# Filler matmuls on the tensor engine around the Gram products of the closing tiles

A Trainium2 kernel in raw Bass, reviewed for correctness before it was run.

## The reference

~~~python
import numpy as np
import jax
import jax.numpy as jnp
def _softmax(x, axis=-1):
    return jax.nn.softmax(x, axis=axis)
def _gelu(x):
    return jax.nn.gelu(x, approximate=True)
def _silu(x):
    return jax.nn.silu(x)
def _sigmoid(x):
    return jax.nn.sigmoid(x)
def _layernorm(x, axis=-1, eps=1e-05):
    m = jnp.mean(x, axis=axis, keepdims=True)
    v = jnp.var(x, axis=axis, keepdims=True)
    return (x - m) / jnp.sqrt(v + eps)
def _scatter_add(tgt, idx, src, axis=0):
    return tgt.at[idx].add(src)
def _segment_sum(src, seg, n):
    return jax.ops.segment_sum(src, seg, n)
kernel_name = 'mk_dlrm_tower_d1_rec_r8_124cbe'
def setup_inputs(seed: int=0):
    np.random.seed(seed)
    _w = jnp.asarray
    def _rec_inputs():
        import jax
        import jax.numpy as jnp
        _tk = jax.random.key(seed)
        dense_ctx = jax.random.normal(jax.random.fold_in(_tk, 190), (2048, 16), jnp.float32)
        ids = jnp.stack([jax.random.randint(jax.random.fold_in(_tk, 200 + f), (2048,), 0, v, jnp.int32) for f, v in enumerate([125000, 1000, 125000, 1000, 125000, 1000, 1000, 1000, 1250, 125000, 125000, 1250, 12500, 125000, 1000, 125000, 1250, 1000, 125000, 1250, 1000, 125000, 1000, 1250, 125000, 1250, 12500, 12500, 12500, 1000, 1250, 125000, 125000, 1000, 12500, 1250, 1000, 1250, 1000, 125000, 1000, 125000, 1250, 1250, 1000, 12500, 12500, 1250, 1000, 1250])], axis=1)
        tbl_0 = 0.05 * jax.random.normal(jax.random.fold_in(_tk, 500 + 0), (125000, 16), jnp.float32)
        tbl_1 = 0.05 * jax.random.normal(jax.random.fold_in(_tk, 500 + 1), (1000, 16), jnp.float32)
        tbl_2 = 0.05 * jax.random.normal(jax.random.fold_in(_tk, 500 + 2), (125000, 16), jnp.float32)
        tbl_3 = 0.05 * jax.random.normal(jax.random.fold_in(_tk, 500 + 3), (1000, 16), jnp.float32)
        tbl_4 = 0.05 * jax.random.normal(jax.random.fold_in(_tk, 500 + 4), (125000, 16), jnp.float32)
        tbl_5 = 0.05 * jax.random.normal(jax.random.fold_in(_tk, 500 + 5), (1000, 16), jnp.float32)
        tbl_6 = 0.05 * jax.random.normal(jax.random.fold_in(_tk, 500 + 6), (1000, 16), jnp.float32)
        tbl_7 = 0.05 * jax.random.normal(jax.random.fold_in(_tk, 500 + 7), (1000, 16), jnp.float32)
        tbl_8 = 0.05 * jax.random.normal(jax.random.fold_in(_tk, 500 + 8), (1250, 16), jnp.float32)
        tbl_9 = 0.05 * jax.random.normal(jax.random.fold_in(_tk, 500 + 9), (125000, 16), jnp.float32)
        tbl_10 = 0.05 * jax.random.normal(jax.random.fold_in(_tk, 500 + 10), (125000, 16), jnp.float32)
        tbl_11 = 0.05 * jax.random.normal(jax.random.fold_in(_tk, 500 + 11), (1250, 16), jnp.float32)
        tbl_12 = 0.05 * jax.random.normal(jax.random.fold_in(_tk, 500 + 12), (12500, 16), jnp.float32)
        tbl_13 = 0.05 * jax.random.normal(jax.random.fold_in(_tk, 500 + 13), (125000, 16), jnp.float32)
        tbl_14 = 0.05 * jax.random.normal(jax.random.fold_in(_tk, 500 + 14), (1000, 16), jnp.float32)
        tbl_15 = 0.05 * jax.random.normal(jax.random.fold_in(_tk, 500 + 15), (125000, 16), jnp.float32)
        tbl_16 = 0.05 * jax.random.normal(jax.random.fold_in(_tk, 500 + 16), (1250, 16), jnp.float32)
        tbl_17 = 0.05 * jax.random.normal(jax.random.fold_in(_tk, 500 + 17), (1000, 16), jnp.float32)
        tbl_18 = 0.05 * jax.random.normal(jax.random.fold_in(_tk, 500 + 18), (125000, 16), jnp.float32)
        tbl_19 = 0.05 * jax.random.normal(jax.random.fold_in(_tk, 500 + 19), (1250, 16), jnp.float32)
        tbl_20 = 0.05 * jax.random.normal(jax.random.fold_in(_tk, 500 + 20), (1000, 16), jnp.float32)
        tbl_21 = 0.05 * jax.random.normal(jax.random.fold_in(_tk, 500 + 21), (125000, 16), jnp.float32)
        tbl_22 = 0.05 * jax.random.normal(jax.random.fold_in(_tk, 500 + 22), (1000, 16), jnp.float32)
        tbl_23 = 0.05 * jax.random.normal(jax.random.fold_in(_tk, 500 + 23), (1250, 16), jnp.float32)
        tbl_24 = 0.05 * jax.random.normal(jax.random.fold_in(_tk, 500 + 24), (125000, 16), jnp.float32)
        tbl_25 = 0.05 * jax.random.normal(jax.random.fold_in(_tk, 500 + 25), (1250, 16), jnp.float32)
        tbl_26 = 0.05 * jax.random.normal(jax.random.fold_in(_tk, 500 + 26), (12500, 16), jnp.float32)
        tbl_27 = 0.05 * jax.random.normal(jax.random.fold_in(_tk, 500 + 27), (12500, 16), jnp.float32)
        tbl_28 = 0.05 * jax.random.normal(jax.random.fold_in(_tk, 500 + 28), (12500, 16), jnp.float32)
        tbl_29 = 0.05 * jax.random.normal(jax.random.fold_in(_tk, 500 + 29), (1000, 16), jnp.float32)
        tbl_30 = 0.05 * jax.random.normal(jax.random.fold_in(_tk, 500 + 30), (1250, 16), jnp.float32)
        tbl_31 = 0.05 * jax.random.normal(jax.random.fold_in(_tk, 500 + 31), (125000, 16), jnp.float32)
        tbl_32 = 0.05 * jax.random.normal(jax.random.fold_in(_tk, 500 + 32), (125000, 16), jnp.float32)
        tbl_33 = 0.05 * jax.random.normal(jax.random.fold_in(_tk, 500 + 33), (1000, 16), jnp.float32)
        tbl_34 = 0.05 * jax.random.normal(jax.random.fold_in(_tk, 500 + 34), (12500, 16), jnp.float32)
        tbl_35 = 0.05 * jax.random.normal(jax.random.fold_in(_tk, 500 + 35), (1250, 16), jnp.float32)
        tbl_36 = 0.05 * jax.random.normal(jax.random.fold_in(_tk, 500 + 36), (1000, 16), jnp.float32)
        tbl_37 = 0.05 * jax.random.normal(jax.random.fold_in(_tk, 500 + 37), (1250, 16), jnp.float32)
        tbl_38 = 0.05 * jax.random.normal(jax.random.fold_in(_tk, 500 + 38), (1000, 16), jnp.float32)
        tbl_39 = 0.05 * jax.random.normal(jax.random.fold_in(_tk, 500 + 39), (125000, 16), jnp.float32)
        tbl_40 = 0.05 * jax.random.normal(jax.random.fold_in(_tk, 500 + 40), (1000, 16), jnp.float32)
        tbl_41 = 0.05 * jax.random.normal(jax.random.fold_in(_tk, 500 + 41), (125000, 16), jnp.float32)
        tbl_42 = 0.05 * jax.random.normal(jax.random.fold_in(_tk, 500 + 42), (1250, 16), jnp.float32)
        tbl_43 = 0.05 * jax.random.normal(jax.random.fold_in(_tk, 500 + 43), (1250, 16), jnp.float32)
        tbl_44 = 0.05 * jax.random.normal(jax.random.fold_in(_tk, 500 + 44), (1000, 16), jnp.float32)
        tbl_45 = 0.05 * jax.random.normal(jax.random.fold_in(_tk, 500 + 45), (12500, 16), jnp.float32)
        tbl_46 = 0.05 * jax.random.normal(jax.random.fold_in(_tk, 500 + 46), (12500, 16), jnp.float32)
        tbl_47 = 0.05 * jax.random.normal(jax.random.fold_in(_tk, 500 + 47), (1250, 16), jnp.float32)
        tbl_48 = 0.05 * jax.random.normal(jax.random.fold_in(_tk, 500 + 48), (1000, 16), jnp.float32)
        tbl_49 = 0.05 * jax.random.normal(jax.random.fold_in(_tk, 500 + 49), (1250, 16), jnp.float32)
        _rk = jax.random.fold_in(_tk, 7)
        W_top1 = 0.0283866 * jax.random.normal(jax.random.fold_in(_tk, 801), (1241, 512), jnp.float32)
        W_top2 = 0.0441942 * jax.random.normal(jax.random.fold_in(_tk, 802), (512, 256), jnp.float32)
        W_top3 = 0.0625 * jax.random.normal(jax.random.fold_in(_tk, 803), (256, 1), jnp.float32)
        b_top1 = jnp.zeros((512,), jnp.float32)
        b_top2 = jnp.zeros((256,), jnp.float32)
        return (dense_ctx, ids, tbl_0, tbl_1, tbl_2, tbl_3, tbl_4, tbl_5, tbl_6, tbl_7, tbl_8, tbl_9, tbl_10, tbl_11, tbl_12, tbl_13, tbl_14, tbl_15, tbl_16, tbl_17, tbl_18, tbl_19, tbl_20, tbl_21, tbl_22, tbl_23, tbl_24, tbl_25, tbl_26, tbl_27, tbl_28, tbl_29, tbl_30, tbl_31, tbl_32, tbl_33, tbl_34, tbl_35, tbl_36, tbl_37, tbl_38, tbl_39, tbl_40, tbl_41, tbl_42, tbl_43, tbl_44, tbl_45, tbl_46, tbl_47, tbl_48, tbl_49, W_top1, b_top1, W_top2, b_top2, W_top3)
    dense_ctx, ids, tbl_0, tbl_1, tbl_2, tbl_3, tbl_4, tbl_5, tbl_6, tbl_7, tbl_8, tbl_9, tbl_10, tbl_11, tbl_12, tbl_13, tbl_14, tbl_15, tbl_16, tbl_17, tbl_18, tbl_19, tbl_20, tbl_21, tbl_22, tbl_23, tbl_24, tbl_25, tbl_26, tbl_27, tbl_28, tbl_29, tbl_30, tbl_31, tbl_32, tbl_33, tbl_34, tbl_35, tbl_36, tbl_37, tbl_38, tbl_39, tbl_40, tbl_41, tbl_42, tbl_43, tbl_44, tbl_45, tbl_46, tbl_47, tbl_48, tbl_49, W_top1, b_top1, W_top2, b_top2, W_top3 = _rec_inputs()
    def _L0_rec_setup():
        import jax, jax.numpy as jnp
        import numpy as np
        _NUM_FIELDS = 50
        _I_IDX, _J_IDX = np.triu_indices(_NUM_FIELDS, k=1)
        key = jax.random.key(seed)
        x = jax.random.normal(key, (2048, _NUM_FIELDS, 16), dtype=jnp.float32)
        return {'x': x}
    _L0_rec_all = _L0_rec_setup()
    _L0_rec_in = {k: v for k, v in _L0_rec_all.items() if k in ()}
    del _L0_rec_all
    return {'dense_ctx': dense_ctx, 'ids': ids, 'tbl_0': tbl_0, 'tbl_1': tbl_1, 'tbl_2': tbl_2, 'tbl_3': tbl_3, 'tbl_4': tbl_4, 'tbl_5': tbl_5, 'tbl_6': tbl_6, 'tbl_7': tbl_7, 'tbl_8': tbl_8, 'tbl_9': tbl_9, 'tbl_10': tbl_10, 'tbl_11': tbl_11, 'tbl_12': tbl_12, 'tbl_13': tbl_13, 'tbl_14': tbl_14, 'tbl_15': tbl_15, 'tbl_16': tbl_16, 'tbl_17': tbl_17, 'tbl_18': tbl_18, 'tbl_19': tbl_19, 'tbl_20': tbl_20, 'tbl_21': tbl_21, 'tbl_22': tbl_22, 'tbl_23': tbl_23, 'tbl_24': tbl_24, 'tbl_25': tbl_25, 'tbl_26': tbl_26, 'tbl_27': tbl_27, 'tbl_28': tbl_28, 'tbl_29': tbl_29, 'tbl_30': tbl_30, 'tbl_31': tbl_31, 'tbl_32': tbl_32, 'tbl_33': tbl_33, 'tbl_34': tbl_34, 'tbl_35': tbl_35, 'tbl_36': tbl_36, 'tbl_37': tbl_37, 'tbl_38': tbl_38, 'tbl_39': tbl_39, 'tbl_40': tbl_40, 'tbl_41': tbl_41, 'tbl_42': tbl_42, 'tbl_43': tbl_43, 'tbl_44': tbl_44, 'tbl_45': tbl_45, 'tbl_46': tbl_46, 'tbl_47': tbl_47, 'tbl_48': tbl_48, 'tbl_49': tbl_49, 'W_top1': W_top1, 'b_top1': b_top1, 'W_top2': W_top2, 'b_top2': b_top2, 'W_top3': W_top3}
def reference(dense_ctx, ids, tbl_0, tbl_1, tbl_2, tbl_3, tbl_4, tbl_5, tbl_6, tbl_7, tbl_8, tbl_9, tbl_10, tbl_11, tbl_12, tbl_13, tbl_14, tbl_15, tbl_16, tbl_17, tbl_18, tbl_19, tbl_20, tbl_21, tbl_22, tbl_23, tbl_24, tbl_25, tbl_26, tbl_27, tbl_28, tbl_29, tbl_30, tbl_31, tbl_32, tbl_33, tbl_34, tbl_35, tbl_36, tbl_37, tbl_38, tbl_39, tbl_40, tbl_41, tbl_42, tbl_43, tbl_44, tbl_45, tbl_46, tbl_47, tbl_48, tbl_49, W_top1, b_top1, W_top2, b_top2, W_top3):
    import jax
    import jax.numpy as jnp
    def _L0_rec_ref(x):
        import jax, jax.numpy as jnp
        import numpy as np
        _NUM_FIELDS = 50
        _I_IDX, _J_IDX = np.triu_indices(_NUM_FIELDS, k=1)
        gram = jnp.einsum('bid,bjd->bij', x, x)
        return gram[:, _I_IDX, _J_IDX]
    e = jnp.stack([tbl_0[ids[:, 0]], tbl_1[ids[:, 1]], tbl_2[ids[:, 2]], tbl_3[ids[:, 3]], tbl_4[ids[:, 4]], tbl_5[ids[:, 5]], tbl_6[ids[:, 6]], tbl_7[ids[:, 7]], tbl_8[ids[:, 8]], tbl_9[ids[:, 9]], tbl_10[ids[:, 10]], tbl_11[ids[:, 11]], tbl_12[ids[:, 12]], tbl_13[ids[:, 13]], tbl_14[ids[:, 14]], tbl_15[ids[:, 15]], tbl_16[ids[:, 16]], tbl_17[ids[:, 17]], tbl_18[ids[:, 18]], tbl_19[ids[:, 19]], tbl_20[ids[:, 20]], tbl_21[ids[:, 21]], tbl_22[ids[:, 22]], tbl_23[ids[:, 23]], tbl_24[ids[:, 24]], tbl_25[ids[:, 25]], tbl_26[ids[:, 26]], tbl_27[ids[:, 27]], tbl_28[ids[:, 28]], tbl_29[ids[:, 29]], tbl_30[ids[:, 30]], tbl_31[ids[:, 31]], tbl_32[ids[:, 32]], tbl_33[ids[:, 33]], tbl_34[ids[:, 34]], tbl_35[ids[:, 35]], tbl_36[ids[:, 36]], tbl_37[ids[:, 37]], tbl_38[ids[:, 38]], tbl_39[ids[:, 39]], tbl_40[ids[:, 40]], tbl_41[ids[:, 41]], tbl_42[ids[:, 42]], tbl_43[ids[:, 43]], tbl_44[ids[:, 44]], tbl_45[ids[:, 45]], tbl_46[ids[:, 46]], tbl_47[ids[:, 47]], tbl_48[ids[:, 48]], tbl_49[ids[:, 49]]], axis=1)
    z = _L0_rec_ref(e)
    z = z.reshape(z.shape[0], -1)
    h = jnp.concatenate([z, dense_ctx], axis=1)
    h = jnp.maximum(h @ W_top1 + b_top1, 0.0)
    h = jnp.maximum(h @ W_top2 + b_top2, 0.0)
    y = h @ W_top3
    return y
_drawn_inputs = setup_inputs
def setup_inputs(seed=0):
    import zlib
    import numpy as np
    out = dict(_drawn_inputs(seed))
    spreads = {'b_top1': (0.0, 0.1), 'b_top2': (0.0, 0.1)}
    factors = {'tbl_0': 5.28,
     'tbl_1': 5.064,
     'tbl_2': 4.573,
     'tbl_3': 4.888,
     'tbl_4': 4.547,
     'tbl_5': 5.155,
     'tbl_6': 4.591,
     'tbl_7': 4.628,
     'tbl_8': 4.946,
     'tbl_9': 4.733,
     'tbl_10': 4.869,
     'tbl_11': 4.682,
     'tbl_12': 4.651,
     'tbl_13': 4.652,
     'tbl_14': 4.907,
     'tbl_15': 4.546,
     'tbl_16': 5.106,
     'tbl_17': 4.425,
     'tbl_18': 5.122,
     'tbl_19': 5.033,
     'tbl_20': 4.705,
     'tbl_21': 4.83,
     'tbl_22': 4.947,
     'tbl_23': 5.099,
     'tbl_24': 4.853,
     'tbl_25': 4.969,
     'tbl_26': 4.868,
     'tbl_27': 5.177,
     'tbl_28': 4.673,
     'tbl_29': 5.063,
     'tbl_30': 5.446,
     'tbl_31': 5.581,
     'tbl_32': 5.003,
     'tbl_33': 4.868,
     'tbl_34': 5.439,
     'tbl_35': 4.65,
     'tbl_36': 4.569,
     'tbl_37': 4.85,
     'tbl_38': 4.752,
     'tbl_39': 4.706,
     'tbl_40': 4.711,
     'tbl_41': 4.776,
     'tbl_42': 4.966,
     'tbl_43': 4.809,
     'tbl_44': 4.942,
     'tbl_45': 4.851,
     'tbl_46': 4.626,
     'tbl_47': 4.145,
     'tbl_48': 4.981,
     'tbl_49': 4.876}
    for name, (base, spread) in spreads.items():
        noise = np.random.default_rng([zlib.crc32(name.encode()), seed]).standard_normal(out[name].shape)
        drawn = base * np.exp(spread * noise) if base else spread * noise
        out[name] = jnp.asarray(drawn.astype(out[name].dtype))
    for name, factor in factors.items():
        out[name] = (out[name] * factor).astype(out[name].dtype)
    return out
~~~

## The kernel before

This version passed the check below.

Parts that the change does not touch are left out, as marked.

~~~python
from contextlib import ExitStack
import numpy as np
import concourse.bass as bass
from concourse import mybir
F32 = mybir.dt.float32
F16 = mybir.dt.float16
I32 = mybir.dt.int32
U32 = mybir.dt.uint32
ALU = mybir.AluOpType
ACT = mybir.ActivationFunctionType
B = 2048
DIM = 16
NF = 50
ND = 16
TILE = 128
TPC = 4
CHUNK = TILE * TPC
NCH = B // CHUNK
NTILES = B // TILE
Q = 4
SPQ = TILE // Q
TWO = 2
STEP = 64
COLS = TILE // TWO
EVACS = 4
SLOTS = SPQ // TWO // EVACS
SCALE = 16.0
ROWS = [125000, 1000, 125000, 1000, 125000, 1000, 1000, 1000, 1250, 125000, 125000, 1250, 12500,
        125000, 1000, 125000, 1250, 1000, 125000, 1250, 1000, 125000, 1000, 1250, 125000, 1250,
        12500, 12500, 12500, 1000, 1250, 125000, 125000, 1000, 12500, 1250, 1000, 1250, 1000,
        125000, 1000, 125000, 1250, 1250, 1000, 12500, 12500, 1250, 1000, 1250]
SMALL_SIZES = (1000, 1250)
MED_SIZE = 12500
SMALL = [f for size in SMALL_SIZES for f in range(NF) if ROWS[f] == size]
NM = 2
MED = [f for f in range(NF) if ROWS[f] == MED_SIZE][:NM]
REST = [f for f in range(NF) if f not in SMALL and f not in MED]
NS, NR = len(SMALL), len(REST)
GRP = 4
EVEN = NS - NS % GRP
FIELD = SMALL[:EVEN] + MED + SMALL[EVEN:] + REST
TP = 125
KS = [ROWS[f] // TP for f in SMALL]
KOFF = [sum(KS[:j]) for j in range(NS)]
KSUM = sum(KS)
KMAX = max(KS)
KM = MED_SIZE // TP
PR = 2
PRM = 4
MGRP = 2
NG = -(-NS // GRP)
NGM = NM // MGRP
TABLES = [range(q * GRP, min(NS, (q + 1) * GRP)) for q in range(NG)] + \
         [range(q * MGRP, (q + 1) * MGRP) for q in range(NGM)]
SLICES = [KS[q * GRP] // PR for q in range(NG)] + [KM // PRM] * NGM
SOFF = [sum(SLICES[:q]) for q in range(NG + NGM + 1)]
RING = 6
IDS_BUFS = 4
PICK_LAG = 6
assert all(KS[j] == PR * SLICES[j // GRP] for j in range(NS)) and len(MED) == NM
WSCALE = 64.0
ZSCALE = 16.0
JJ = NF // 2
JS = EVEN // 2
JM = NM // 2
WORDS = 2 * DIM
PICK_BITS = NS + 2 * NM
MED_HALF = MED_SIZE // PRM // 2
ST = 11
TOP = 5
PIECES = []
_p = 0
for _g in range(4):
    _r = ST * _g + TOP + 1
    PIECES.append((_r, NF - _r, ST * _g, ST, _p, 0))
    _p += NF - _r
TOP_P = _p
for _g in range(5):
    PIECES.append((ST * _g + 1, TOP, ST * _g, TOP, TOP_P + TOP * (_g // 2), TOP * (_g % 2)))
DENSE_P = TOP_P + 3 * TOP
DENSE_R = 2
DENSE_K = ND // DENSE_R
KP = DENSE_P + DENSE_R
NCOL = NF - 1
HID1, HID2 = 512, 256
N1, N2 = HID1 // 128, HID2 // 128
PLOADS = 4
W1_KS = [range(i * ST // (NG // 2), (i + 1) * ST // (NG // 2)) for i in range(NG // 2)]
PB = [sum(KS[:min(NS, i * GRP * NG // PLOADS)]) for i in range(PLOADS + 1)]
NGS = NG + NGM
SLICES_ALL = SOFF[NGS]
FIRST_SLICE = [SLICES_ALL * n for n in range(NCH + 1)]
FIRST_GROUP = [NGS * n for n in range(NCH + 1)]
ORDER = [(n, q) for n in range(NCH) for q in range(NGS)]
SLOT_AT = [-(-SLICES_ALL * t // TPC) for t in range(TPC + 1)]
GROUP_POS = 8
EARLY = 11
MIDDLE = 13
def slice_of(s):
    q = next(q for q in range(NG + NGM) if s < SOFF[q + 1])
    return q, s - SOFF[q]
def slices_at(t, g):
    lo, hi = SLOT_AT[t], SLOT_AT[t + 1]
    return range(lo + (hi - lo) * g // GROUP_POS, lo + (hi - lo) * (g + 1) // GROUP_POS)
def end_of(o):
    n, q = ORDER[o]
    return FIRST_SLICE[n] + SOFF[q + 1]
def half_slot_of_end(o):
    n, q = ORDER[o]
    if n == 0:
        return 0
    at = SOFF[q + 1] - 1
    t = next(t for t in range(TPC) if at < SLOT_AT[t + 1])
    late = 2 * (at - SLOT_AT[t]) >= SLOT_AT[t + 1] - SLOT_AT[t]
    return 2 * ((n - 1) * TPC + t) + late
LOADS_FIRST = FIRST_GROUP[1] + IDS_BUFS - NGM
LOADS_AT = [[o for o in range(LOADS_FIRST, len(ORDER)) if half_slot_of_end(o - IDS_BUFS) == h]
            for h in range(2 * NTILES)]
IDS_COLS = NCH * NS * CHUNK // 128
IDSM_ROWS = NCH * NM
IDSM_COLS = IDSM_ROWS * CHUNK // 128
MOVES = ((0, 1), (2, 3), (4, 5), (6, 7), (8,), (), (), ())
PIECE_INC = 16 * TWO * len(PIECES)
BIG_PIECES, CORNERS = PIECES[:6], PIECES[6:]
LAST = NTILES - 1
FINAL = (NCH - 1) * TPC
LAST_KS = (range(0, 6), range(6, ST))
LAST_J = (JS + JM, JS + JM + 5, JJ)
LAST_FIELDS = 2 * (LAST_J[1] - LAST_J[0]) - 1
HALVES = 2 * EVACS
FILL_FROM, FILL = 2, 2
def halves_of(T):
    return HALVES * (T - FINAL + 1)
FEED = 5
TURN_STEP, L2_STEP = 5, 7
L1_MM = ST * 3
ONE_K = ST - 1
L1_BETWEEN = 6
LAG = 3
AHEAD = 8
PACE = 3
PIECE_K = 4
MED_PIECE = KM // 4
def build(nc, small, med, big, ids_small, ids_med, ids_sample, ids_big, dense, w1, w2, b2, w3, y):
    ctx = ExitStack()
    with ctx:
        def sb(name, shape, dt):
            return ctx.enter_context(nc.sbuf_tensor(name, shape, dt))
        def sem(name):
            return ctx.enter_context(nc.semaphore(name))
        ids16_dram = nc.dram_tensor("ids16_dram", (NCH * NS, CHUNK), F16).ap()
        ids16m_dram = nc.dram_tensor("ids16m_dram", (IDSM_ROWS, CHUNK), F16).ap()
        parts = sb("parts", [128, KSUM, 2, DIM], F16)
        parts_med = sb("parts_med", [128, NM, KM * 2 * DIM], F16)
        w1_sb = sb("w1_sb", [128, ST, 2, HID1], F16)
        w2_sb = sb("w2_sb", [128, N1, HID2], F32)
        w3_sb = sb("w3_sb", [128, HID2], F32)
        b2_sb = sb("b2_sb", [128, HID2], F32)
        identity = sb("identity", [128, 128], F32)
        rows = sb("rows", [128, len(SMALL_SIZES), KMAX // PR], F32)
        rows_med = sb("rows_med", [128, KM // PRM], F32)
        odd = sb("odd", [128, 2, TPC, PICK_BITS], I32)
        ids_bc = sb("ids_bc", [128, IDS_BUFS, GRP, CHUNK], F16)
        onehot = sb("onehot", [128, RING, GRP, CHUNK], F16)
        looked = sb("looked", [128, NG, 2, TPC, 2, PR, WORDS], F16)
        looked_med = sb("looked_med", [128, NGM, MGRP, TPC, PRM, WORDS], F16)
        gidx = sb("gidx", [128, NTILES, NR], I32)
        emb = sb("emb", [128, TPC, NR, DIM], F32)
        split = sb("split", [128, TPC, JJ, 3, DIM, 2], F16)
        turned = sb("turned", [128, 2, SPQ, STEP], F16)
        turned2 = sb("turned2", [128, 2, SPQ, NF], F16)
        gram = sb("gram", [128, 2, NCOL * COLS], F32)
        z_both = sb("z_both", [128, 2, 2 * ST * TILE], F32)
        z = z_both[:, 0, :].rearrange("p (i a k b) -> p i a k b", i=2, a=TWO, b=COLS)
        z_parts = z_both[:, 1, :].bitcast(F16).rearrange("p (i s k b) -> p i s k b", i=2, s=2, b=TILE)
        h1 = sb("h1", [128, HID1], F32)
        h1_turned = sb("h1_turned", [128, N1, TILE], F32)
        y_row = h1[0:NTILES, 0:TILE]
        h2 = sb("h2", [128, HID2], F32)
        offsets = h2[:, 0:128]
        y_sb = sb("y_sb", [128, NTILES], F32)
        stage = gram[:, :, :].rearrange("p a n -> p (a n)")
        w1_f32 = z_both[:, :, :].rearrange("p a n -> p (a n)").rearrange("p (k n) -> p k n", n=HID1)
        small_f32 = stage[:, 0:KSUM * DIM].rearrange("p (k d) -> p k d", d=DIM)
        def staged(after, cols):
            return (stage[:, after:after + cols].bitcast(I32), stage[:, after + cols:after + 2 * cols].bitcast(I32),
                    stage[:, after + 2 * cols:after + 2 * cols + cols // 2].bitcast(F16))
        ids_i32, pair_i32, ids16 = staged(KSUM * DIM, IDS_COLS)
        idm_i32, quad_i32, idm16 = staged(KSUM * DIM + IDS_COLS * 5 // 2, IDSM_COLS)
        med_f32 = (parts_med[:, 1, :].bitcast(F32), gram[:, 0, 0:KM * DIM])
        def med_parts(m):
            return parts_med[:, m, :].rearrange("p (k s d) -> p k s d", s=2, d=DIM)
        gram_ps = ctx.enter_context(nc.psum_tensor("gram_ps", [128, Q, 512], F32))
        look_ps = ctx.enter_context(nc.psum_tensor("look_ps", [128, 2, 512], F32))
        start_banks = (look_ps, gram_ps[:, 0:2, :])
        hid_ps = ctx.enter_context(nc.psum_tensor("hid_ps", [128, HID1], F32))
        mid_ps = ctx.enter_context(nc.psum_tensor("mid_ps", [128, N1, TILE], F32))
        hid_last = gram_ps[:, 0, :]
        late_ps = look_ps[:, 0, 0:HID1 // 2].rearrange("p (n b) -> p n b", n=N1 // 2)
        out_ps = mid_ps[:, 0:N2, :].rearrange("p n b -> p (n b)")
        ids_in = sem("ids_in")
        sample_in = [sem(f"sample_in{i}") for i in range(2)]
        small_in = [sem(f"small_in{i}") for i in range(PLOADS)]
        med_in = [sem(f"med_in{i}") for i in range(NM)]
        pairs_made = sem("pairs_made")
        ids_cast = sem("ids_cast")
        ids_saved = sem("ids_saved")
        odd_made = sem("odd_made")
        weights_in = sem("weights_in")
        rows_made = sem("rows_made")
        hi_made = sem("hi_made")
        parts_ready = sem("parts_ready")
        med_hi = sem("med_hi")
        med_lo = sem("med_lo")
        gidx_first = sem("gidx_first")
        gidx_rest = sem("gidx_rest")
        gathered = [sem(f"gathered{t}") for t in range(TPC)]
        emb_read = sem("emb_read")
        ids_bc_in = [sem(f"ids_bc_in{i}") for i in range(IDS_BUFS)]
        onehot_ready = sem("onehot_ready")
        onehot_used = sem("onehot_used")
        looked_ready = sem("looked_ready")
        narrowed = sem("narrowed")
        picks_begun = sem("picks_begun")
        picked = sem("picked")
        moved = sem("moved")
        dve_step = sem("dve_step")
        turned_ready = sem("turned_ready")
        gram_done = sem("gram_done")
        gram_copied = sem("gram_copied")
        w1_hi = sem("w1_hi")
        w1_lo = sem("w1_lo")
        w1_ready = sem("w1_ready")
        z_hi = sem("z_hi")
        z_split = sem("z_split")
        packed = [sem(f"packed{h}") for h in range(2)]
        packs_begun = sem("packs_begun")
        dense_in = [sem(f"dense_in{i}") for i in range(2)]
        mlp_done = sem("mlp_done")
        mlp_copied = sem("mlp_copied")
        offsets_made = sem("offsets_made")
        identity_made = sem("identity_made")
        biased = sem("biased")
        scored = sem("scored")
        gathered_last = sem("gathered_last")
        half_done = sem("half_done")
        half_by_act = sem("half_by_act")
        half_by_dve = sem("half_by_dve")
        hid_by_dve = sem("hid_by_dve")
        corners_in = sem("corners_in")
        y_turned = sem("y_turned")
        y_copied = sem("y_copied")
        y_out = sem("y_out")
        def piece_of(piece, T, a):
            r0, nr, c0, ncol, p0, k0 = piece
            return (z[p0:p0 + nr, T % 2, a, k0:k0 + ncol, :].rearrange("p k b -> p (k b)"),
                    gram[a * STEP + r0:a * STEP + r0 + nr, T % 2, c0 * COLS:(c0 + ncol) * COLS])
        def products(T):
            return z[0:KP, T % 2, :, :, :].rearrange("p a k b -> p k a b")
        def halves(T, x):
            return z_parts[0:KP, T % 2, x, :, :].rearrange("p k (a b) -> p k a b", a=TWO)
        def evacuation(T, e, a):
            at = slice(a * STEP, a * STEP + NF)
# ... lines 264 to 274 left out
        def _(sp):
# ... lines 276 to 291 left out
            def pack(T, sides=range(TWO), pieces=PIECES):
                if T >= 2:
                    sp.wait_ge(z_split, T - 1)
                sp.sem_inc(packs_begun, 1)
                sp.dma_start(z[DENSE_P:KP, T % 2, :, 0:DENSE_K, :].rearrange("p a k b -> p a (k b)"),
                             dense[:, T, :, :]).then_inc(dense_in[T % 2], 16)
                if T < FINAL:
# ... lines 299 to 344 left out
        def _(pool):
# ... lines 346 to 366 left out
            for s in range(len(SMALL_SIZES)):
                k = SMALL_SIZES[s] // TP // PR
                nc.gpsimd.iota(rows[0:TP, s, 0:k], [[1, k]], base=0, channel_multiplier=k,
                               allow_small_or_imprecise_dtypes=True)
            nc.gpsimd.iota(rows_med[0:TP, :], [[1, KM // PRM]], base=-MED_HALF, channel_multiplier=KM // PRM,
                           allow_small_or_imprecise_dtypes=True).then_inc(rows_made, 1)
            nc.gpsimd.iota(offsets[:, :], [[1, 128]], base=0, channel_multiplier=-1,
                           allow_small_or_imprecise_dtypes=True).then_inc(offsets_made, 1)
            pool.wait_ge(gidx_first, 16)
            gathers(0)
# ... lines 377 to 387 left out
        def _(dve):
# ... lines 389 to 543 left out
            def w1_low(i0, i1):
                for i in range(i0, i1):
                    dve.wait_ge(w1_hi, i + 1)
                    for k in W1_KS[i]:
                        last = nc.vector.scalar_tensor_tensor(w1_sb[0:KP, k, 1, :], w1_f32[0:KP, k, :], WSCALE,
                                                              w1_sb[0:KP, k, 0, :], ALU.mult, ALU.subtract)
                last.then_inc(w1_lo, 1)
            def slot(T):
# ... lines 552 to 623 left out
            split_products(FINAL - 1)
            for h in range(HALVES):
                copy_half(FINAL + 1, h)
            score(FINAL - 2)
            split_products(FINAL)
            score(FINAL - 1)
            split_rows(LAST - 1)
            turn(LAST - 1)
            for h in range(HALVES):
                copy_half(LAST - 1, h)
            split_products(LAST - 2)
            last_rows(0)
            score(LAST - 3)
            last_rows(1)
            for h in range(HALVES):
                copy_half(LAST, h)
            split_products(LAST - 1)
            score(LAST - 2)
            activate(LAST - 1)
            copy_turned(LAST - 1, N1, mlp_copied)
            for i in range(len(LAST_KS)):
                split_last(i)
            score(LAST - 1)
            copy_turned(LAST, N1 // 2, hid_by_dve)
            score(LAST)
        @block.tensor
        def _(pe):
            def look_up(n, s, banks=(look_ps,)):
                q, k = slice_of(s)
                o = FIRST_GROUP[n] + q
                at_ring = (FIRST_SLICE[n] + s) % RING
                if k == 0 and o >= len(banks):
                    pe.wait_ge(looked_ready, o + 1 - len(banks))
                pe.wait_ge(onehot_ready, FIRST_SLICE[n] + s + 1)
                bank = banks[o % len(banks)]
                for i, j in enumerate(TABLES[q]):
                    if q < NG:
                        width = PR * WORDS
                        half, side = i // 2, i % 2
                        moving = parts[0:TP, KOFF[j] + PR * k:KOFF[j] + PR * (k + 1), :, :]
                    else:
                        width = PRM * WORDS
                        half, side = i, 0
                        moving = med_parts(j)[0:TP, PRM * k:PRM * (k + 1), :, :]
                    for t in range(TPC):
                        at = (t * 2 + side) * width if q < NG else t * width
                        last = nc.tensor.matmul(
                            bank[:, half, at:at + width], onehot[0:TP, at_ring, i, t * TILE:(t + 1) * TILE],
                            moving.rearrange("p i s d -> p (i s d)"), start=(k == 0 and side == 0 and t == 0),
                            stop=(k == SLICES[q] - 1), skip_group_check=True)
                last.then_inc(onehot_used, 1)
            def dots(T, e):
                if e == 0:
                    pe.wait_ge(turned_ready, 2 * T + 2)
                if EVACS * T + e > 0:
                    pe.wait_ge(gram_copied, TWO * (EVACS * T + e))
                for i in range(SLOTS):
                    b = TWO * (SLOTS * e + i)
                    for buf in (turned, turned2):
                        for r in range(Q):
                            p = slice(32 * r, 32 * r + 32)
                            last = nc.tensor.matmul(
                                gram_ps[:, r, i * TWO * NF:(i + 1) * TWO * NF],
                                turned[p, T % 2, b:b + TWO, :].rearrange("p a m -> p (a m)"),
                                buf[p, T % 2, b:b + TWO, 0:NF], start=(buf is turned), stop=(buf is turned2))
                last.then_inc(gram_done, 1)
            def half_dots(T, h):
                if h == 0:
                    pe.wait_ge(turned_ready, 2 * T + (2 if T < LAST else 4))
                if T == FINAL and h == 0:
                    pe.wait_ge(gram_copied, TWO * EVACS * T)
                if T > FINAL or h >= 2:
                    pe.wait_ge(half_by_act, halves_of(T - 1) + h - 1)
                    pe.wait_ge(half_by_dve, halves_of(T - 1) + h - 1)
                for i in range(SLOTS):
                    b = TWO * (SLOTS * (h // 2) + i)
                    for buf in (turned, turned2):
                        for r in range(Q // 2 * (h % 2), Q // 2 * (h % 2 + 1)):
                            p = slice(32 * r, 32 * r + 32)
                            last = nc.tensor.matmul(
                                gram_ps[:, r, i * TWO * NF:(i + 1) * TWO * NF],
                                turned[p, T % 2, b:b + TWO, :].rearrange("p a m -> p (a m)"),
                                buf[p, T % 2, b:b + TWO, 0:NF], start=(buf is turned), stop=(buf is turned2))
                last.then_inc(half_done, 1)
            def last_mlp():
                T = LAST
                for i, ks in enumerate(LAST_KS):
                    pe.wait_ge(z_hi, T + 1 + i)
                    for k in ks:
                        for w in range(2):
                            nc.tensor.matmul(hid_last, z_parts[0:KP, T % 2, 0, k, :], w1_sb[0:KP, k, w, :],
                                             start=(k == 0 and w == 0), stop=False)
                    pe.wait_ge(z_split, T + 1 + i)
                    for k in ks:
                        last = nc.tensor.matmul(hid_last, z_parts[0:KP, T % 2, 1, k, :], w1_sb[0:KP, k, 0, :],
                                                start=False, stop=(k == ST - 1))
                last.then_inc(mlp_done, 1)
                pe.wait_ge(scored, T)
                for n in range(N1):
                    if n % 2 == 0:
                        pe.wait_ge(mlp_copied, 2 * T + 1 + n // 2)
                    out = (mid_ps, late_ps)[n // 2]
                    turn = nc.tensor.transpose(out[:, n % 2, :], h1[:, n * 128:(n + 1) * 128], identity[:, :])
                    if n % 2 == 1:
                        turn.then_inc(mlp_done, 1)
                for n in range(N1):
                    if n == 0:
                        pe.wait_ge(hid_by_dve, 1)
                    if n == N1 // 2:
                        pe.wait_ge(mlp_copied, 2 * T + 3)
                    last = nc.tensor.matmul(out_ps, h1_turned[:, n, :], w2_sb[:, n, :],
                                            start=(n == 0), stop=(n == N1 - 1))
                last.then_inc(mlp_done, 1)
            def first_layer(T, i):
                k, (w, x) = i // 3, ((0, 0), (1, 0), (0, 1))[i % 3]
                return nc.tensor.matmul(hid_ps[:, :], z_parts[0:KP, T % 2, x, k, :], w1_sb[0:KP, k, w, :],
                                        start=(i == 0), stop=(i == L1_MM - 1))
            def first_part(T, i0, i1):
                if i0 == 0:
                    pe.wait_ge(z_split, T + 1)
                    pe.wait_ge(mlp_copied, 2 * T - 1)
                for i in range(i0, i1):
                    last = first_layer(T, i)
                if i1 == L1_MM:
                    last.then_inc(mlp_done, 1)
            def high_part(T, i0, i1):
                if i0 == 0:
                    pe.wait_ge(z_hi, T + 1)
                    pe.wait_ge(mlp_copied, 2 * T - 1)
                for i in range(i0, i1):
                    nc.tensor.matmul(hid_ps[:, :], z_parts[0:KP, T % 2, 0, i // 2, :], w1_sb[0:KP, i // 2, i % 2, :],
                                     start=(i == 0), stop=False)
            def low_part(T):
                pe.wait_ge(z_split, T + 1)
                for k in range(ST):
                    last = nc.tensor.matmul(hid_ps[:, :], z_parts[0:KP, T % 2, 1, k, :], w1_sb[0:KP, k, 0, :],
                                            start=False, stop=(k == ST - 1))
                last.then_inc(mlp_done, 1)
            def mlp(T, g):
                if g < FEED:
                    if g == 0:
                        pe.wait_ge(z_split, T + 1)
                        if T >= 1:
                            pe.wait_ge(mlp_copied, 2 * T - 1)
                    for i in range(g * L1_MM // FEED, (g + 1) * L1_MM // FEED):
                        last = first_layer(T, i)
                    if g == FEED - 1:
                        last.then_inc(mlp_done, 1)
                elif g == TURN_STEP:
                    if T == 0:
                        pe.wait_ge(identity_made, 1)
                    else:
                        pe.wait_ge(scored, T)
                    pe.wait_ge(mlp_copied, 2 * T + 1)
                    for n in range(N1):
                        last = nc.tensor.transpose(mid_ps[:, n, :], h1[:, n * 128:(n + 1) * 128], identity[:, :])
                    last.then_inc(mlp_done, 1)
                elif g == L2_STEP:
                    pe.wait_ge(mlp_copied, 2 * T + 2)
                    for n in range(N1):
                        last = nc.tensor.matmul(out_ps, h1_turned[:, n, :], w2_sb[:, n, :],
                                                start=(n == 0), stop=(n == N1 - 1))
                    last.then_inc(mlp_done, 1)
            def slot(T):
                for g in range(GROUP_POS):
                    if T >= 1 and g % 2 == 0:
                        dots(T - 1, g // 2)
                    if T >= 3:
                        mlp(T - 3, g)
                    if T < (NCH - 1) * TPC:
                        for s in slices_at(T % TPC, g):
                            look_up(T // TPC + 1, s)
            for s in range(SOFF[NG]):
                if s in SOFF:
                    pe.wait_ge(parts_ready, SOFF.index(s) * PLOADS // NG + 1)
                look_up(0, s, banks=start_banks)
            pe.wait_ge(med_lo, NM)
            for s in range(SOFF[NG], SLICES_ALL):
                look_up(0, s)
            for T in range((NCH - 1) * TPC + 1):
                if T == TPC - 1:
                    pe.wait_ge(weights_in, 16 * 4)
                    pe.wait_ge(w1_ready, 1)
                slot(T)
            for h in range(HALVES):
                half_dots(FINAL, h)
                first_part(FINAL - 2, 2 * h, 2 * h + 2)
            first_part(FINAL - 2, 2 * HALVES, L1_MM)
            mlp(FINAL - 2, TURN_STEP)
            mlp(FINAL - 2, L2_STEP)
            for h in range(HALVES):
                half_dots(FINAL + 1, h)
            first_part(FINAL - 1, 0, L1_MM)
            mlp(FINAL - 1, TURN_STEP)
            first_part(FINAL, 0, L1_BETWEEN)
            mlp(FINAL - 1, L2_STEP)
            first_part(FINAL, L1_BETWEEN, L1_MM)
            for h in range(HALVES):
                half_dots(LAST - 1, h)
            mlp(FINAL, TURN_STEP)
            mlp(FINAL, L2_STEP)
            first_part(LAST - 2, 0, L1_MM)
            mlp(LAST - 2, TURN_STEP)
            mlp(LAST - 2, L2_STEP)
            fill = 0
            for h in range(HALVES):
                half_dots(LAST, h)
                if h >= FILL_FROM:
                    high_part(LAST - 1, fill, fill + FILL)
                    fill += FILL
            high_part(LAST - 1, fill, 2 * ST)
            low_part(LAST - 1)
            mlp(LAST - 1, TURN_STEP)
            mlp(LAST - 1, L2_STEP)
            last_mlp()
            pe.wait_ge(scored, NTILES)
            nc.tensor.transpose(hid_ps[0:NTILES, 0:TILE], y_sb[:, :], identity[:, :]).then_inc(y_turned, 1)
        @block.scalar
        def _(act):
            def copy_dots(T, e):
                if e == 0 and T >= 2:
                    act.wait_ge(packed[T % 2], PIECE_INC * (T // 2))
                if e == 0 and T < 2:
                    act.wait_ge(med_lo, NM)
                act.wait_ge(gram_done, EVACS * T + e + 1)
                for a in range(TWO):
                    out, src = evacuation(T, e, a)
                    nc.scalar.activation(out, src, ACT.Copy, scale=1.0 / (SCALE * SCALE)).then_inc(gram_copied, 1)
            def copy_half(T, h):
                if h == 0:
                    act.wait_ge(packed[T % 2], PIECE_INC * (T // 2))
                act.wait_ge(half_done, halves_of(T - 1) + h + 1)
                out, src = half_evacuation(T, h, 0)
                nc.scalar.activation(out, src, ACT.Copy, scale=1.0 / (SCALE * SCALE)).then_inc(half_by_act, 1)
            def last_mlp():
                act.wait_ge(mlp_done, 3 * LAST + 1)
                for i in range(2):
                    cols = slice(i * HID1 // 2, (i + 1) * HID1 // 2)
                    nc.scalar.activation(h1[:, cols], hid_last[:, cols], ACT.Relu, scale=1.0 / (WSCALE * ZSCALE))\
                        .then_inc(mlp_copied, 1)
                act.wait_ge(mlp_done, 3 * LAST + 3)
                nc.scalar.activation(h1_turned[:, N1 // 2:, :], late_ps, ACT.Copy).then_inc(mlp_copied, 1)
            def copy_lookups(n, q, banks=(look_ps,)):
                o = FIRST_GROUP[n] + q
                if n > 0:
                    act.wait_ge(moved, FIRST_GROUP[n - 1] + q + 1)
                act.wait_ge(onehot_used, end_of(o))
                bank = banks[o % len(banks)]
                if q >= NG:
                    src = bank[:, :, :]
                    out = looked_med[:, q - NG, :, :, :, :].rearrange("p a t i w -> p a (t i w)")
                elif len(TABLES[q]) == GRP:
                    src = bank[:, :, :]
                    out = looked[:, q, :, :, :, :, :].rearrange("p h t a i w -> p h (t a i w)")
                else:
                    src = bank[:, 0, :].rearrange("p (t w) -> p t w", t=TPC)[:, :, 0:PR * WORDS]
                    out = looked[:, q, 0, :, 0, :, :].rearrange("p t i w -> p t (i w)")
                nc.scalar.activation(out, src, ACT.Copy).then_inc(looked_ready, 1)
            def move(n, q):
                act.wait_ge(picked, FIRST_GROUP[n] + q + 1)
                if q == 0 and n > 0:
                    act.wait_ge(turned_ready, 2 * TPC * n)
                if q >= NG:
                    last = nc.scalar.activation(
                        split[:, :, JS + q - NG, 0:2, :, :].rearrange("p t s d a -> p t (s d) a"),
                        looked_med[:, q - NG, :, :, 0, :].rearrange("p a t w -> p t w a"), ACT.Copy)
                else:
                    cnt = len(TABLES[q])
                    for h in range(-(-cnt // 2)):
                        j = TABLES[q][0] // 2 + h
                        j = j if j < JS else j + JM
                        na = min(2, cnt - 2 * h)
                        last = nc.scalar.activation(
                            split[:, :, j, 0:2, :, 0:na].rearrange("p t s d a -> p t (s d) a"),
                            looked[:, q, h, :, 0:na, 0, :].rearrange("p t a w -> p t w a"), ACT.Copy)
                last.then_inc(moved, 1)
            def split_products(T):
                act.wait_ge(packed[T % 2], PIECE_INC * (T // 2 + 1))
                act.wait_ge(dense_in[T % 2], 16 * (T // 2 + 1))
                if T >= 2:
                    act.wait_ge(mlp_done, 3 * (T - 2) + 1)
                nc.scalar.activation(halves(T, 0), products(T), ACT.Copy, scale=ZSCALE).then_inc(z_hi, 1)
            def split_last(i):
                T, ks = LAST, slice(LAST_KS[i].start, LAST_KS[i].stop)
                if i == 0:
                    act.wait_ge(packed[T % 2], PIECE_INC * (T // 2 + 1) - 16 * TWO * len(CORNERS))
                    act.wait_ge(corners_in, 16 * TWO * len(CORNERS))
                    act.wait_ge(dense_in[T % 2], 16 * (T // 2 + 1))
                    act.wait_ge(mlp_done, 3 * (T - 2) + 1)
                nc.scalar.activation(halves(T, 0)[:, ks], products(T)[:, ks], ACT.Copy, scale=ZSCALE).then_inc(z_hi, 1)
            def pack(T, pieces):
                act.wait_ge(z_split, T - 1)
                act.wait_ge(half_by_act, halves_of(T))
                act.wait_ge(half_by_dve, halves_of(T))
                for piece in pieces:
                    out, src = piece_of(piece, T, 1)
                    act.dma_start(out, src).then_inc(packed[T % 2], 16)
            def copy_mlp(T, g):
                if g == FEED - 1:
                    act.wait_ge(mlp_done, 3 * T + 1)
                    nc.scalar.activation(h1[:, :], hid_ps[:, :], ACT.Relu, scale=1.0 / (WSCALE * ZSCALE))\
                        .then_inc(mlp_copied, 1)
                elif g == TURN_STEP + 1:
                    act.wait_ge(mlp_done, 3 * T + 2)
                    nc.scalar.activation(h1_turned[:, :, :], mid_ps[:, :, :], ACT.Copy).then_inc(mlp_copied, 1)
            def med_high(i):
                act.wait_ge(med_in[i], 16)
                if i > 0:
                    act.wait_ge(med_lo, i)
                nc.scalar.activation(med_parts(i)[0:TP, :, 0, :],
                                     med_f32[i][0:TP, :].rearrange("p (k d) -> p k d", d=DIM), ACT.Copy,
                                     scale=SCALE).then_inc(med_hi, 1)
            def slot(T):
                n = T // TPC + 1
                for g in range(GROUP_POS):
                    if g % 2 == 1 and T >= 1:
                        copy_dots(T - 1, g // 2)
                    if T >= 3:
                        copy_mlp(T - 3, g)
                    if T == 0 and g == 0:
                        for q in range(NG, NGS):
                            copy_lookups(0, q)
                    if T == 0 and g == 2:
                        for q in range(NG, NGS):
                            move(0, q)
# ... lines 949 to 965 left out
            for q in range(NG):
# ... lines 967 to 969 left out
                if q >= NG // 2:
                    if q == NG // 2:
                        act.wait_ge(weights_in, 16 * 4)
                    ks = slice(W1_KS[q - NG // 2].start, W1_KS[q - NG // 2].stop)
                    nc.scalar.activation(w1_sb[0:KP, ks, 0, :], w1_f32[0:KP, ks, :], ACT.Copy, scale=WSCALE)\
                        .then_inc(w1_hi, 1)
            for q in (NG - 2, NG - 1):
# ... lines 977 to 1011 left out
def pair_rows():
    zero = NF * (NF - 1) // 2 + ND
    at = np.full((KP, ST), zero)
    seen = 0
    for r0, nr, c0, ncol, p0, k0 in PIECES:
# ... lines 1017 to 1023 left out
    for d in range(ND):
        at[DENSE_P + d // DENSE_K, d % DENSE_K] = NF * (NF - 1) // 2 + d
    assert at[KP - 1, ONE_K] == zero
    at[KP - 1, ONE_K] = zero + 1
    return at
def kernel(**inputs):
# ... lines 1030 to 1037 left out
    at = pair_rows()
    at = np.concatenate([at, np.full((128 - KP, ST), NF * (NF - 1) // 2 + ND)])
    w1 = np.concatenate([a["W_top1"], np.zeros((1, HID1), np.float32), a["b_top1"].reshape(1, HID1)])[at]
    dense = a["dense_ctx"].reshape(NTILES, Q, EVACS, SLOTS, TWO, DENSE_R, DENSE_K).transpose(5, 0, 4, 6, 2, 1, 3)\
# ... lines 1042 to 1062 left out
    ap = {k: nc.dram_tensor(k, v.shape, mybir.dt.from_np(v.dtype), kind="ExternalInput").ap()
          for k, v in arrays.items()}
    y = nc.dram_tensor("y", (NTILES, TILE), F32, kind="ExternalOutput").ap()
# ... lines 1066 to 1071 left out
~~~

## The change

The tail of the tensor engine's program has stretches where it waits for the scalar and vector engines to evacuate half-banks of Gram products, and its clock can drop during those waits. The change adds `keep_warm`, which issues dummy 128x512 fp16 matmuls on operands already in SBUF. Their results go to the second lookup bank, which is idle once the table lookups are over. Sixteen run before the Gram products of tile 13, and two follow each half of tiles 13 and 14, so the real matmuls behind them should run at the full clock.

~~~diff
--- before.py
+++ after.py
@@ -128,8 +128,9 @@
 LAST_J = (JS + JM, JS + JM + 5, JJ)
 LAST_FIELDS = 2 * (LAST_J[1] - LAST_J[0]) - 1
 HALVES = 2 * EVACS
 FILL_FROM, FILL = 2, 2
+WARM, WARM_HALF = 16, 2
 def halves_of(T):
     return HALVES * (T - FINAL + 1)
 FEED = 5
 TURN_STEP, L2_STEP = 5, 7
@@ -745,8 +746,12 @@
                 for i in range(i0, i1):
                     last = first_layer(T, i)
                 if i1 == L1_MM:
                     last.then_inc(mlp_done, 1)
+            def keep_warm(count):
+                for i in range(count):
+                    nc.tensor.matmul(look_ps[:, 1, :], z_parts[0:KP, 0, 0, i % ST, :], w1_sb[0:KP, i % ST, 0, :],
+                                     start=True, stop=True)
             def high_part(T, i0, i1):
                 if i0 == 0:
                     pe.wait_ge(z_hi, T + 1)
                     pe.wait_ge(mlp_copied, 2 * T - 1)
@@ -810,17 +815,20 @@
                 first_part(FINAL - 2, 2 * h, 2 * h + 2)
             first_part(FINAL - 2, 2 * HALVES, L1_MM)
             mlp(FINAL - 2, TURN_STEP)
             mlp(FINAL - 2, L2_STEP)
+            keep_warm(WARM)
             for h in range(HALVES):
                 half_dots(FINAL + 1, h)
+                keep_warm(WARM_HALF)
             first_part(FINAL - 1, 0, L1_MM)
             mlp(FINAL - 1, TURN_STEP)
             first_part(FINAL, 0, L1_BETWEEN)
             mlp(FINAL - 1, L2_STEP)
             first_part(FINAL, L1_BETWEEN, L1_MM)
             for h in range(HALVES):
                 half_dots(LAST - 1, h)
+                keep_warm(WARM_HALF)
             mlp(FINAL, TURN_STEP)
             mlp(FINAL, L2_STEP)
             first_part(LAST - 2, 0, L1_MM)
             mlp(LAST - 2, TURN_STEP)
~~~

## The check

The check is the build for the chip, then a run in the instruction-level simulator with its race detector on. The run must end, and the outputs must be finite and agree with the reference within bounds. The ways it can end:

A. it passes
B. a data race: two accesses to the same memory (SBUF, PSUM or DRAM) that nothing orders, a PSUM bank conflict among them
C. a semaphore race: a wait that different increments can meet, or an increment or clear that is not ordered with a wait and can change what the wait sees
D. deadlock or hang: instructions wait on each other for ever, whether the build finds the cycle, the simulator stops, or the run times out
E. NaN or inf turns up in an output or on the way
F. wrong values: finite, but they differ from the reference by more than the check allows
G. a read of memory that was never written or still holds another tile's data, or an access out of bounds
H. the build refuses the kernel: no space, an operand or instruction that the hardware rules do not allow, or a check of the builder such as low-precision accumulation
I. the chip stops the program with an error

## The review, before the run

Constants: FINAL = 12, LAST = 15, HALVES = 8, ST = 11. `keep_warm` touches three things: it writes `look_ps[:, 1, :]`, and it reads `z_parts[0:KP, 0, 0, i % ST, :]` and `w1_sb[0:KP, i % ST, 0, :]`. It neither waits on nor increments anything.

**`look_ps` bank 1 (write).** The last lookups are issued in slot 11. ScalarE reads them in `copy_lookups`. No later `look_up` waits on `looked_ready`, so another chain must order the read. That chain is `looked_ready`, then the picks (`picked`), `move` (`moved`), the turn of tile 12, and `turned_ready`, on which `half_dots(12, 0)` waits. It depends partly on hidden DVE lines, but tile 12 needs that data. `late_ps` is bank 0 only, and nothing reads bank 1 afterwards. Safe.

**`w1_sb` (read).** It is written once, and PE waits on `w1_ready` at T = 3. Safe.

**Shapes and accumulation.** K = KP, M = 128 and N = 512 fp32 is exactly one bank. Each matmul has `start=True, stop=True`, and the lookup groups there have ended. As the Trainium skill's "PSUM — Partial Sum Buffer" states, a first matmul clears written-bits only in its own bank and quadrants, so open groups in `hid_ps` and `gram_ps` are untouched. The operands are finite, initialised fp16.

**Semaphore counts.** `mlp_done` stays at 3 per tile (4 for tile 15) and `half_done` at 8 per tile. No wait shifts, so there is no new deadlock.

**`z_parts[:, 0, 0]` (read).** This place deserves the least trust. It is the high half for every even tile. ScalarE rewrites it in `split_products(T)` through `halves(T, 0)`. The write-after-read guard is `act.wait_ge(mlp_done, 3 * (T - 2) + 1)`, beside `packed` and `dense_in`. It was designed when the first layer of T-2 was the last reader.

For T = 12 the guard is `mlp_done >= 31`, the end of `first_part(10)`. PE then issues `mlp(10, TURN_STEP)`, `mlp(10, L2_STEP)`, `keep_warm(16)`, and the eight `half_dots(13, h)` with two fillers each. All 32 filler matmuls read slot 0 after the event that permits overwriting it. `packed[0]` for tile 12 needs only tile 12's copies, and `dense_in` gives no later ordering.

The remaining protection is ScalarE's program order, which is hidden. The DVE twin runs `copy_half(FINAL + 1, h)` for all h, then `split_products(FINAL)`. If ScalarE mirrors it, `copy_half(13, 7)` waits for `half_done >= 8 + 8 = 16`. That orders the first sixteen fillers and the pairs after h = 0..6. The pair after h = 7 comes after the increment to 16. It reads k = 0 and 1 while ScalarE may write all 11 k of tile 12.

Only a wait on a later PE event would close this, such as `copy_mlp(11, FEED - 1)` with `mlp_done >= 34`, ahead of `split_products(12)`. That order is unlikely. PE runs `first_part(FINAL, 0, L1_BETWEEN)` straight after turning tile 11, so the split should already be done during `first_part(11)`.

The results are discarded, so values stay right. The unordered read and write of the same SBUF bytes remain, and the race detector is part of the check.

**Tile 14.** `split_products(14)` writes the same slot. In the DVE order it follows `copy_half(15, h)`, whose `half_done` comes from `half_dots(15)`, behind every filler. The fillers after `half_dots(14, h)` read tile 12's settled data. Probably safe.

**Low halves.** DVE writes `halves(T, 1)`, which `keep_warm` does not read. Safe.

**Numerics.** No live result changes.

Chances: A 22%, B 72%, C 1%, D 1%, E 0.5%, F 1%, G 0.5%, H 1.5%, I 0.5%.

Forecast: B.

## The result

The version failed with a data race.

~~~text
RaceCondition: Single-core race (core 0)
WRITE(z_both) without proper synchronization with prior op READ(z_both) which is PE instruction #5138, but this WRITE is only synchronized with PE instructions through #5137.
Prior Instruction I-8192 :  PE Matmult out=[dt.float32@look_ps_set+512:[[1024, 128], [1, 512]]] in=[dt.float16@w1_sb_set:[[11264, 127], [1, 512]], dt.float16@z_both_set+5632:[[11264, 127], [1, 128]]] start_tensor_calc=True stop_tensor_calc=True tile_size=(128, 128) tile_position=(0, 0) 
Current Instruction I-9245 : ACT Activation wait:S[mlp_done]>=31 out=[dt.float16@z_both_set+5632:[[11264, 127], [1, 1408]]] in=[dt.float32@z_both_set:[[5632, 127], [64, 11], [704, 2], [1, 64]], 0, 16, 0] func=ActivationFunctionType.Copy  update:S[z_hi]++1
~~~

## The repair

A later version passed the same check. Against the failing version:

~~~diff
--- before.py
+++ after.py
@@ -743,19 +743,19 @@
                 if i0 == 0:
                     pe.wait_ge(z_split, T + 1)
                     pe.wait_ge(mlp_copied, 2 * T - 1)
                 for i in range(i0, i1):
                     last = first_layer(T, i)
                 if i1 == L1_MM:
                     last.then_inc(mlp_done, 1)
             def keep_warm(count):
                 for i in range(count):
-                    nc.tensor.matmul(look_ps[:, 1, :], z_parts[0:KP, 0, 0, i % ST, :], w1_sb[0:KP, i % ST, 0, :],
+                    nc.tensor.matmul(look_ps[:, 1, :], w1_sb[0:KP, i % ST, 0, 0:TILE], w1_sb[0:KP, i % ST, 0, :],
                                      start=True, stop=True)
             def high_part(T, i0, i1):
                 if i0 == 0:
                     pe.wait_ge(z_hi, T + 1)
                     pe.wait_ge(mlp_copied, 2 * T - 1)
                 for i in range(i0, i1):
                     nc.tensor.matmul(hid_ps[:, :], z_parts[0:KP, T % 2, 0, i // 2, :], w1_sb[0:KP, i // 2, i % 2, :],
                                      start=(i == 0), stop=False)
             def low_part(T):
~~~

## Why

**The lines.** The fault is the stationary operand of `keep_warm`, `z_parts[0:KP, 0, 0, i % ST, :]`. The filler matmuls increment nothing, and this memory is rewritten for every even tile. The writer is `split_products(T)` on ScalarE, guarded by `act.wait_ge(mlp_done, 3 * (T - 2) + 1)`. That guard names the first layer of T-2 as the last reader, and the fillers come after it.

**Reading the message.** `z_both` holds 5632 fp32, or 11264 fp16, per partition. Its second half begins at fp16 element 5632, which is slot 0, high half, k = 0. The write covers 1408 = 11 × 128 elements, the whole high half of slot 0. Its wait `S[mlp_done]>=31` gives 3(T − 2) + 1 = 31, so this is `split_products(12)`. The matmul writes `look_ps` bank 1 and reads 128 elements from +5632 and `w1_sb` at offset 0, so it is a filler with `i % ST` = 0.

**Which filler.** Counting only matmuls and transposes in PE code order:
- Lookups: 256 + 240 + 20 + 200 = 716 per chunk, times 4, give 2864.
- `dots` for tiles 0 to 11, at 128 each, bring the total to 4400.
- `mlp` for tiles 0 to 9, at 33 + 4 + 4 each, bring it to 4810.
- `half_dots(12, h)` adds 128 and all of tile 10's MLP adds 41, giving 4979.
- `keep_warm(WARM)` reaches 4995.
- Seven rounds of 16 products and 2 fillers reach 5121, and `half_dots(13, 7)` ends at 5137.

So #5138 is the first filler after h = 7, with k = 0, as the message shows.

**Order of events.** The last matmul of `half_dots(13, 7)` raises `half_done` to 16. `copy_half(13, 7)` waits for `halves_of(12) + 8` = 16. An order through that value covers PE up to #5137 and no further. The write may then start while #5138 is still reading. The first 30 fillers are covered. #5139, with k = 1, lies in the same written range and has no order either, though the tool named only #5138.

**The repair.** Its one changed line replaces the operand with `w1_sb[0:KP, i % ST, 0, 0:TILE]`, which has the same [127, 128] shape. `w1_sb` is built once, and PE waits with `pe.wait_ge(w1_ready, 1)` before slot 3. No printed line writes it afterwards. The fillers no longer read `z_both`, so the pair in the message no longer exists. This cures the race by removing the conflicting access and does not merely hide it.

The unchanged parts were innocent: the fillers' output bank, their counts and their placement are the same in the version that passed.

**Not settled.** ScalarE's closing order is left out above, so the exact path to #5137 is inferred from the count and from `copy_half`. The run stopped at this report. Whether the fillers after `half_dots(14, h)` also raced with `split_products(14)` is not shown. DVE's printed order puts its part of that split after all of `copy_half(LAST, h)`, but ScalarE cannot do the same: `high_part(LAST - 1, 0, 2)`, issued between `half_dots(LAST, 2)` and `half_dots(LAST, 3)`, waits for `z_hi` to reach 15, so ScalarE's split must come before its `copy_half(LAST, 3)`. A `copy_half(LAST, 0)` ahead of the split would be enough to cover these fillers, but the printed lines do not show one.

## On a chip

By the code, the outputs would not be harmed: a filler could read a mix of tile 10's and tile 12's products, but its result goes to `look_ps` bank 1, which no printed line reads after the lookups. The Trainium skill's "SBUF — State Buffer" gives TensorE and ScalarE separate SBUF ports, so no stall is expected either. No run on a chip is shown.

## The review in hindsight

The review was right in letter and in place. The deciding step was to compare the guard of `split_products(12)`, `mlp_done >= 31`, with PE's program order, and to see that all 32 early fillers come after that event. It then used `copy_half(13, 7)` and `half_done >= 16` to narrow the uncovered reads to the pair after h = 7. The message names the first of that pair.

ScalarE's order was hidden, and the review said so. It used the printed DVE order as a guide and gave a reason why a later wait was unlikely: PE starts `first_part(FINAL, 0, L1_BETWEEN)` straight after turning tile 11.

It also kept apart harmless values and unordered accesses, so the discarded result did not lead it to forecast a pass. One step was loose. For tile 14 it leaned on the DVE order, but PE's wait for `z_hi` 15 in `high_part(LAST - 1, 0, 2)` comes before `half_dots(LAST, 3)`, so ScalarE's split of tile 14 cannot follow all eight copies of tile 15. The run does not show whether its "probably safe" holds there.

## What to carry to other kernels

When a change adds a reader that raises no semaphore, find every later writer of its operands and check which event each writer's guard waits for. A guard tuned to the old last reader does not by itself cover a new one placed behind it. Work that follows the last increment of a loop is outside any wait on that increment, even if every earlier trip is covered. For dummy work, prefer operands that are written once and not rewritten, and check that the reader has already waited for that write; the race detector objected here even though the result is thrown away.
